# A change to a kernel

A Trainium2 kernel in raw Bass. Each change is traced through the code before it is run; then its result is given, and at the end why.

## The inputs

From the reference program:

~~~python
kernel_name = 'mk_xattn_ffn_d4_seqx_r8_9b6396'
~~~

The reference program's inputs, by name, type and shape:

~~~text
x: float32 [16, 128, 256]
ctx_512: float32 [16, 128, 64]
L0_xattn_Wc: float32 [256, 256]
L0_xattn_bc: float32 [256]
L0_ffn_router_w: float32 [2048, 256]
L0_ffn_router_b: float32 [2048]
L0_ffn_expert_w: float32 [8, 256, 256]
L0_ffn_expert_b: float32 [8, 256]
L1_xattn_Wq: float32 [2048, 256]
L1_xattn_w_kc_q: float32 [16, 128, 192]
L1_xattn_w_kc_kv: float32 [16, 128, 64]
L1_xattn_W_qr: float32 [16, 192, 64]
L1_xattn_W_kr: float32 [16, 64, 64]
L1_xattn_Wo: float32 [256, 2048]
L1_ffn_w_gate: float32 [704, 256]
L1_ffn_w_up: float32 [704, 256]
L1_ffn_w_down: float32 [256, 704]
L1_ffn_up_reorder_index: int32 [256]
L1_ffn_down_reorder_index: int32 [704]
L2_xattn_Wq: float32 [2048, 256]
L2_xattn_w_kc_q: float32 [16, 128, 192]
L2_xattn_w_kc_kv: float32 [16, 128, 64]
L2_xattn_W_qr: float32 [16, 192, 64]
L2_xattn_W_kr: float32 [16, 64, 64]
L2_xattn_Wo: float32 [256, 2048]
L2_ffn_gate_w: float32 [16, 256]
L2_ffn_u: float32 [1024, 256]
L2_ffn_g: float32 [1024, 256]
L2_ffn_d: float32 [256, 1024]
L3_xattn_Wq: float32 [256, 256]
L3_xattn_Wkv_expand: float32 [512, 64]
L3_xattn_Wout: float32 [256, 256]
L3_ffn_gate_w: float32 [256, 16]
L3_ffn_expert_bias: float32 [16]
L3_ffn_shared_gate_w: float32 [256, 128]
L3_ffn_shared_up_w: float32 [256, 128]
L3_ffn_shared_down_w: float32 [128, 256]
L3_ffn_experts_gate_up: float32 [16, 256, 256]
L3_ffn_experts_down: float32 [16, 128, 256]
~~~

## The kernel

This version passes the check below. Parts that the changes do not touch are left out, as marked.

~~~python
from contextlib import ExitStack
import numpy as np
import concourse.bass as bass
from concourse import mybir
F32 = mybir.dt.float32
BF16 = mybir.dt.bfloat16
I32 = mybir.dt.int32
ALU = mybir.AluOpType
ACT = mybir.ActivationFunctionType
AX = mybir.AxisListType
P = 128
TILES = 16
D = 256
KC = D // P
H = 16
DC = 64
# ... lines 17 to 84 left out
def first(i):
    return type(i) is int and i == 0
def last(i, ahead):
    return type(i) is int and i + ahead >= TILES
def row(t, i):
    return t[:, bass.ds(i, 1), :].rearrange("p a n -> p (a n)")
def cols(ap, n):
    return ap.rearrange("p (k a) -> p k a", a=1).to_broadcast([ap.shape[0], ap.shape[1], n])
def build(nc, ins, out, stop=99):
    ctx = ExitStack()
    with ctx:
        def sb(name, shape, dt=F32):
            return ctx.enter_context(nc.sbuf_tensor(name, shape, dt))
        scope, owned = [ctx], []
        def sems(prefix, names):
            made = {n: scope[-1].enter_context(nc.semaphore(prefix + "_" + n)) for n in names.split()}
            owned.extend(made.values())
            return made
        cat, cn = const_layout()
# ... lines 104 to 120 stand in the diff
        RS = sb("RS", [P, TILES])
        st6 = sb("st6", [P, 6])
        mv = sb("mv", [P, 2])
        vr = sb("vr", [P, 1])
        mhalf = sb("mhalf", [P, 1])
# ... lines 126 to 131 stand in the diff
        ps = ctx.enter_context(nc.psum_tensor("ps", [P, 8, 512], F32))
        def const(name, rows=P):
            o, w = cat[name]
            return C[0:rows, o:o + w]
        ident, ones, pair = const("ident"), const("ones"), const("pair")
        G = sems("g", "consts x ctx out half wl kv kvt kvs b w bs b3 one3")
# ... lines 138 to 140 left out
            def take(self, n, rows=P):
                a = arena[0:rows, self.at:self.at + n]
                self.at += n
                assert self.at <= ARN, self.at
                return a
        LN_STEPS = 1
        def norm_dve(dve, st, S, i, turned="xT"):
# ... lines 148 to 150 left out
            dve.sem_inc(S["seen"], 1)
            dve.bn_aggr(mv[:, :], st6[:, :]).then_inc(S["mv"], 1)
            dve.wait_ge(S["mv"], i + 1)
            dve.tensor_scalar(vr[:, :], mv[:, 1:2], EPS, None, ALU.add).then_inc(S["var"], 1)
            dve.wait_ge(S["rstd"], i + 1)
            if not first(i):
                dve.wait_ge(S[turned], i)
            dve.tensor_scalar(xn[:, :], xt, mv[:, 0:1], rstd[:, 0:1], ALU.subtract, ALU.mult).then_inc(S["xn"], 1)
        def norm_pool(pool, S, i):
            pool.wait_ge(S["var"], i + 1)
            pool.tensor_tensor(rstd[:, :], vr[:, :], mhalf[:, :], ALU.pow).then_inc(S["rstd"], 1)
        def norm_pe(pe, S, i):
            pe.wait_ge(S["xn"], i + 1)
            for c in range(KC):
                t = pe.transpose(ps[:, 4, c * P:(c + 1) * P], xn[:, c * P:(c + 1) * P], ident)
            t.then_inc(S["xT"], 1)
# ... lines 167 to 174 stand in the diff
                dve.tensor_reduce(mx[:, 4 * b:4 * b + 4], sc, AX.X, ALU.max).then_inc(S["mx"], 1)
# ... lines 176 to 194 stand in the diff
        def exp_act(act, S, i, scale, b):
            act.wait_ge(S["sub"], 4 * i + (b + 1))
            act.activation(prb[:, 4 * b:4 * b + 4, :], prb[:, 4 * b:4 * b + 4, :], ACT.Exp, scale=scale).then_inc(S["exp"], 1)
# ... lines 198 to 247 stand in the diff
            norm_dve(dve, None, S, 0)
            front(0)
            after(0)
            softmax_dve(dve, S, 0)
            norm_dve(dve, None, S, 1)
            front(1)
            with dve.Fori(0, LAST - 1) as i:
# ... lines 255 to 309 stand in the diff
                    early(i)
            norm_pe(pe, S, 0)
            begin(0)
            front(0)
            scores(0)
            norm_pe(pe, S, 1)
            begin(1)
            front(1)
            with pe.Fori(0, LAST - 1) as i:
# ... lines 319 to 331 stand in the diff
            kr = A.take(TILES * 2 * DC).rearrange("p (t n) -> p t n", t=TILES)
            t1 = A.take(TILES * DC).rearrange("p (t n) -> p t n", t=TILES)
            @block.sync
            def _(sp):
                sp.dma_start(C[:, :], ins["consts"]).then_inc(G["consts"], 16)
                sp.dma_start(CTX[:, :, :], ins["ctx"]).then_inc(G["ctx"], 16)
                sp.dma_start(X[:, :, :], ins["x"]).then_inc(G["x"], 16)
# ... lines 339 to 347 stand in the diff
                dve.wait_ge(G["consts"], 16)
                dve.wait_ge(G["ctx"], 16)
                hc = DC // 2
                def tab(name, a, b):
                    return const(name)[:, a:b].rearrange("p (a n) -> p a n", a=1).to_broadcast([P, TILES, b - a])
                st(dve.tensor_tensor(t1[:, :, 0:hc], CTX[:, :, hc:DC], tab("sink", 0, hc), ALU.mult))
                st(dve.tensor_tensor(t1[:, :, hc:DC], CTX[:, :, 0:hc], tab("sink", hc, DC), ALU.mult))
# ... lines 355 to 361 stand in the diff
                for q in range(4):
                    for k in range(4):
                        t = pe.transpose(ps[:, q, k * P:(k + 1) * P], kr[:, 4 * q + k, :], ident)
                    t.then_inc(G["kvt"], 1)
            @block.scalar
            def _(act):
                for q in range(4):
                    act.wait_ge(G["kvt"], q + 1)
# ... lines 370 to 376 stand in the diff
        parts = A.take(3 * N0 // P).bitcast(BF16).rearrange("p (k m n) -> p k m n", k=3, m=2)
        b3 = A.take(N0, 3).bitcast(BF16)
        ones3 = A.take(P // 2, 3).bitcast(BF16)
        AFTER_F0 = A.at
        def load_f0(sp):
            for m, n in enumerate(("b0r", "b0e")):
                sp.dma_start(b16[:, m, :], ins[n].rearrange("a (p n) -> (a p) n", p=P)).then_inc(G["b"], 16)
            for n, t in (("w0r", rw), ("w0e", ew)):
                sp.dma_start(t, ins[n]).then_inc(G["w"], 16)
            sp.wait_ge(G["bs"], 6)
            for k in range(3):
                for m in range(2):
                    sp.dma_start(b3[k:k + 1, m * N0:(m + 1) * N0].rearrange("a (p n) -> a p n", p=P),
                                 parts[:, k, m, :]).then_inc(G["b3"], 16)
        def split_bias(pool):
            st = Steps(pool, G["bs"])
            pool.memset(ones3, 1.0).then_inc(G["one3"], 1)
            pool.wait_ge(G["b"], 32)
# ... lines 395 to 397 left out
            pool.wait_ge(G["one3"], 1)
        def layer0_attn():
            S = sems("a0", NORM + " " + TAIL + " w kd pl vc seen2 xb")
            A = Arena()
# ... lines 402 to 408 stand in the diff
                def _(sp):
                    sp.dma_start(rep, ins["ctx_rep"]).then_inc(S["w"], 16)
                    sp.dma_start(wc, ins["w0c"]).then_inc(S["w"], 16)
                    sp.dma_start(bc, ins["b0c"]).then_inc(S["w"], 16)
                    load_f0(sp)
                @block.gpsimd
# ... lines 415 to 423 stand in the diff
                    def front(i):
# ... lines 425 to 436 stand in the diff
                    def keys(i):
# ... lines 438 to 444 stand in the diff
                    def scores(i):
                        pe.wait_ge(S["xnT"], i + 1)
# ... lines 447 to 463 stand in the diff
            def experts(n):
                return A.take(n * D).rearrange("p (e o) -> p e o", e=n)
            xTs = [xnT[:, :, :], A.take(KC * P).rearrange("p (c s) -> p c s", c=KC)]
            L = [b[:, :, :].rearrange("p h t -> p (h t)").rearrange("p (e o) -> p e o", e=E0) for b in (prb, prT)]
# ... lines 468 to 470 left out
            assert A0.at <= AFTER_A0
# ... lines 472 to 485 left out
            with nc.Block() as block:
                @block.gpsimd
                def _(pool):
                    def body(i, u):
# ... lines 490 to 494 left out
                        pool.sem_inc(S["pl"], 1)
                        pool.tensor_tensor(EX[u], L[u], bc(hi1, E0), ALU.subtract).then_inc(S["sub"], 1)
                        pool.wait_ge(S["ex"], i + 1)
                        pool.sem_inc(S["pl"], 1)
                        pool.tensor_tensor(df, df, ones[:, 0:1].to_broadcast([P, D]), ALU.add).then_inc(S["ex1"], 1)
                        pool.wait_ge(S["mask"], i + 1)
                        pool.wait_ge(S["exps"], i + 1)
                        pool.sem_inc(S["pl"], 1)
# ... lines 503 to 507 left out
                def _(pe):
                    pe.wait_ge(G["w"], 32)
                    pe.wait_ge(G["b3"], 96)
                    pe.wait_ge(G["one3"], 1)
# ... lines 512 to 526 left out
                    def logits(i, u):
                        pe.wait_ge(S["xnT"], i + 1)
                        def free(q):
                            if q and not first(i):
                                pe.wait_ge(S["lgs"], 4 * i + (q - 3))
                        maps(i, u, rw, 0, 0, free, S["lg"])
                    def outputs(i, u):
                        def free(q):
                            if not first(i):
                                pe.wait_ge(S["fin"], E0 * i + (2 * q + 2 - E0))
# ... lines 537 to 548 left out
                def _(act):
                    def columns(i, u):
                        act.wait_ge(S["xT"], i + 1)
                        act.activation(xTs[u], ps[:, 0, 0:KC * P].rearrange("p (c s) -> p c s", c=KC), ACT.Copy).then_inc(S["xnT"], 1)
                    def keep(i, u, q):
                        act.wait_ge(S["lg"], 4 * i + (q + 1))
                        if q == 0 and not (type(i) is int and i < 2):
                            act.wait_ge(S["me"], i - 1)
                            act.sem_inc(S["seen"], 1)
                        act.activation(L[u][:, 2 * q:2 * q + 2, :], ps[:, q, :].rearrange("p (e o) -> p e o", e=2), ACT.Copy).then_inc(S["lgs"], 1)
                    def body(i, u):
# ... lines 560 to 564 left out
                        act.wait_ge(S["sub"], i + 1)
# ... lines 566 to 577 left out
                def _(dve):
                    net = Steps(dve, S["net"], 9)
                    fin = Steps(dve, S["fin"], E0)
                    def norm(i):
# ... lines 582 to 584 left out
                        dve.sem_inc(S["seen"], 1)
                        dve.bn_aggr(mv[:, :], st6[:, :]).then_inc(S["mv"], 1)
                        dve.wait_ge(S["mv"], i + 1)
                        dve.tensor_scalar(vr[:, :], mv[:, 1:2], EPS, None, ALU.add).then_inc(S["var"], 1)
                    def normalise(i):
# ... lines 590 to 592 left out
                        dve.tensor_scalar(xn[:, :], row(X, i), mv[:, 0:1], rstd[:, 0:1], ALU.subtract, ALU.mult).then_inc(S["xn"], 1)
                    def two_largest(i, u):
# ... lines 595 to 604 left out
                        if not first(i):
                            dve.wait_ge(S["sub"], i)
# ... lines 607 to 629 left out
                    def body(i, u):
# ... lines 631 to 639 left out
                        dve.reciprocal(wt, df).then_inc(S["wt"], 1)
# ... lines 641 to 648 left out
        def latent_attn(layer):
            S = sems(f"a{layer}", NORM + " " + TAIL + " wr wv wkq wq f fs r rTs kc vc ql qp qs seen2")
            rot = layer == 2
            A = Arena()
            bf = A.take(8 * D)
            af = A.take(KC * H * 2 * HQ if rot else KC * H * DC)
            dm = A.take(2 * H * DC, HQ).rearrange("p (c h d) -> p c h d", c=2, h=H)
            keep = A.at
            wq = A.take(H * D).rearrange("p (h n) -> p h n", h=H)
            if rot:
                kq = A.take(H * 2 * HQ).rearrange("p (h q) -> p h q", h=H)
            else:
                kq = A.take(2 * H * P, HQ).rearrange("p (c h k) -> p c h k", c=2, h=H)
            wo = A.take(H * D).rearrange("p (h n) -> p h n", h=H)
            kv = A.take(H * DC).rearrange("p (h d) -> p h d", h=H)
# ... lines 664 to 670 stand in the diff
                def _(sp):
                    n = str(layer)
                    sp.dma_start(qr[0], ins[f"w{n}qr"][:, 0:8 * 2 * HQ]).then_inc(S["wr"], 16)
                    sp.dma_start(qr[1], ins[f"w{n}qr"][:, 8 * 2 * HQ:]).then_inc(S["wr"], 16)
                    sp.dma_start(kr, ins[f"w{n}kr"]).then_inc(S["wr"], 16)
                    sp.dma_start(kv, ins[f"w{n}kv"]).then_inc(S["wv"], 16)
                    sp.dma_start(wo, ins[f"w{n}o"]).then_inc(S["wv"], 16)
# ... lines 678 to 680 left out
                def _(pe):
                    pe.wait_ge(S["wr"], 48)
                    for c in range(2):
                        for h in range(H):
                            q = qr[h // 8].rearrange("p (h q) -> p h q", h=8)[:, h % 8, c * HQ:(c + 1) * HQ]
                            t = pe.matmul(ps[0:HQ, 2 * c + h // 8, (h % 8) * DC:(h % 8 + 1) * DC], q, kr[:, h, :], start=True, stop=True)
# ... lines 687 to 714 left out
                def _(act):
                    act.wait_ge(S["f"], 1)
                    act.activation(dm, ps[0:HQ, 0:4, :].rearrange("p (c b) (h d) -> p c (b h) d", c=2, d=DC), ACT.Copy).then_inc(S["fs"], 1)
                    act.wait_ge(S["f"], 2)
                    act.activation(bf.rearrange("p (b n) -> p b n", b=4), ps[:, 4:8, :], ACT.Copy).then_inc(S["fs"], 1)
                    if not rot:
                        act.wait_ge(S["f"], 3)
                        act.activation(mh, ps[:, 0:2, :].rearrange("p b (h d) -> p (b h) d", d=DC), ACT.Copy).then_inc(S["fs"], 1)
                        act.wait_ge(S["f"], 4)
                        act.activation(af.rearrange("p (b n) -> p b n", b=4), ps[:, 4:8, :], ACT.Copy).then_inc(S["fs"], 1)
                    else:
                        for q in range(KC * H // 2):
                            act.wait_ge(S["f"], 3 + q)
                            act.activation(af[:, q * 4 * HQ:(q + 1) * 4 * HQ], ps[:, q % 8, 0:4 * HQ], ACT.Copy).then_inc(S["fs"], 1)
# ... lines 729 to 731 left out
            G8 = H // 2
            with nc.Block() as block:
                @block.gpsimd
                def _(pool):
                    def front(i):
                        if not first(i):
                            pool.wait_ge(S["sc"], 4 * i)
                        pool.sem_inc(S["seen2"], 1)
                        pool.tensor_copy(kcur[:, 0:P], row(KVT, i)).then_inc(S["kc"], 1)
                        if rot:
                            for g in range(G8):
                                if g >= 2:
                                    pool.wait_ge(S["r"], G8 * i + (g - 1))
# ... lines 745 to 754 stand in the diff
                        if rot:
                            for g in range(G8):
                                q = ps[0:HQ, 4 + g % 2, :].rearrange("p (f k s) -> p f k s", f=2, k=2)
                                dve.wait_ge(S["ql"], G8 * i + (g + 1))
                                if g >= 2:
                                    dve.wait_ge(S["qs"], 2 * G8 * i + (2 * g - 2))
                                for f in range(2):
                                    dve.tensor_tensor(qc[:, g % 2, f, :, :], q[:, f, :, :], tab("cosq", f), ALU.mult)
                                    dve.tensor_tensor(qs[:, g % 2, 1 - f, :, :], q[:, 1 - f, :, :], tab("sinq", 1 - f), ALU.mult).then_inc(S["qp"], 1)
# ... lines 764 to 777 stand in the diff
                        if g >= 2:
                            pe.wait_ge(S["qp"], 2 * G8 * i + (2 * g - 2))
                        for f in range(2):
                            for k in range(2):
                                for c in range(KC):
                                    o = (c * H + 2 * g + k) * 2 * HQ + f * HQ
                                    t = pe.matmul(ps[0:HQ, 4 + g % 2, (2 * f + k) * P:(2 * f + k + 1) * P], af[:, o:o + HQ], xnT[:, c, :], start=(c == 0), stop=(c == KC - 1))
                        t.then_inc(S["ql"], 1)
                    def rotated(i, g):
                        for f in range(2):
                            pe.wait_ge(S["qs"], 2 * G8 * i + (2 * g + f + 1))
                            for k in range(2):
                                t = pe.matmul(ps[DC * k:DC * k + DC, 6 + g // 4, (g % 4) * P:(g % 4 + 1) * P], dm[:, f, 2 * g + k, :],
# ... lines 791 to 795 left out
                    def front(i):
                        if rot:
                            for g in range(1, G8):
                                queries(i, g)
                                rotated(i, g - 1)
                            rotated(i, G8 - 1)
                        else:
                            pe.wait_ge(S["xnT"], i + 1)
                            for q in range(2):
                                for k in range(4):
                                    for c in range(KC):
                                        m = 4 * q + k
                                        t = pe.matmul(ps[:, 5 + q, k * P:(k + 1) * P], af[:, c * 1024 + m * P:c * 1024 + (m + 1) * P], xnT[:, c, :],
                                                      start=(c == 0), stop=(c == KC - 1))
                                t.then_inc(S["r"], 1)
                    def scores(i):
# ... lines 812 to 830 stand in the diff
            A = Arena()
# ... lines 832 to 853 left out
            with nc.Block() as block:
# ... lines 855 to 859 left out
                def _(pool):
                    pool.wait_ge(S["idx"], 16)
                    for n, src in (("g", "w1gate"), ("u", "w1up")):
                        for c in range(FC1):
                            pool.indirect_dma_start(nat[n][:, c, :], None, ins[src], bass.IndirectOffsetOnAxis(ap=idx[:, c:c + 1], axis=0)).then_inc(S["ga"], 16)
# ... lines 865 to 913 left out
                def _(act):
                    for k, n in enumerate("dgu"):
# ... lines 916 to 918 left out
                        act.activation(ws[n], flat[:, 0:w], ACT.Copy).then_inc(S["bcs"], 1)
                        act.wait_ge(S["qT"], k + 1)
                        if n == "d":
                            act.activation(qT["d"][:, 0:FC1 - 1, :], psb[:, 0:(FC1 - 1) * D].rearrange("p (c n) -> p c n", n=D), ACT.Copy)
                            act.activation(qT["d"][0:FL1, FC1 - 1, :], psb[0:FL1, (FC1 - 1) * D:FC1 * D], ACT.Copy).then_inc(S["qTs"], 1)
                        else:
                            act.activation(qT[n], psb[:, 0:2048].rearrange("p (c n) -> p c n", c=2)[:, :, 0:FF1], ACT.Copy).then_inc(S["qTs"], 1)
                    act.wait_ge(S["qTs"], 3)
            with nc.Block() as block:
# ... lines 928 to 932 left out
                def _(dve):
# ... lines 934 to 960 left out
                    def result(i):
# ... lines 962 to 965 left out
                        dve.tensor_tensor(row(X, i), row(X, i), V[:, 0:D], ALU.add).then_inc(S["xo"], 1)
                        dve.wait_ge(S["xo"], i + 1)
                    def step(i):
                        gate_up(i)
                        if not first(i):
                            result(i - 1)
                        if not last(i, 1):
                            rows_in(i + 1)
                        hidden(i)
# ... lines 975 to 1087 left out
        def top_two(dve, st, Z, s1, s2, w, m1, m2, top):
            first = const("first").rearrange("p (a e) -> p a e", a=1).to_broadcast([P, TILES, E2])
# ... lines 1090 to 1099 left out
        def layer2_ffn():
            S = sems("f2", "seen bn mv var rstd xn xT xnT dve w xt lg lgs ex vt vts cnt gs q qs vm vmt vms rt rts g u rb sil ir o xo warm")
# ... lines 1102 to 1107 left out
            T, add = (A.take(1).bitcast(I32) for _ in range(2))
# ... lines 1109 to 1129 left out
            with nc.Block() as block:
# ... lines 1131 to 1136 left out
                def _(dve):
# ... lines 1138 to 1155 left out
                    with dve.Fori(0, DIGITS) as b:
# ... lines 1157 to 1161 left out
                        dve.tensor_reduce(cnt[:, 0:3], m3, AX.X, ALU.add).then_inc(S["cnt"], 1)
# ... lines 1163 to 1172 left out
                    dve.tensor_reduce(cnt[:, 1:2], eq, AX.X, ALU.add).then_inc(S["cnt"], 1)
# ... lines 1174 to 1187 left out
                def _(pe):
                    pe.wait_ge(S["vt"], 1)
                    pe.transpose(ps[:, 4, 0:P], m, ident).then_inc(S["vt"], 1)
# ... lines 1191 to 1197 left out
                    pe.transpose(ps[:, 4, P:2 * P], V, ident).then_inc(S["vmt"], 1)
# ... lines 1199 to 1202 left out
            with nc.Block() as block:
                @block.tensor
                def _(pe):
                    pe.wait_ge(S["w"], 64)
                    with pe.Fori(0, TILES // GT) as i:
# ... lines 1208 to 1219 left out
                        for k in range(GT):
                            if k >= 2:
                                pe.wait_ge(S["xo"], GT * i + (k - 1))
# ... lines 1223 to 1234 left out
                def _(dve):
                    st = Steps(dve, S["q"], 8)
                    with dve.Fori(0, TILES // GT) as i:
# ... lines 1238 to 1245 left out
                        for k in range(GT):
                            dve.wait_ge(S["o"], GT * i + (k + 1))
                            xk = X[:, bass.ds(i * GT + k, 1), :].rearrange("p a n -> p (a n)")
                            dve.tensor_tensor(xk, ps[:, 6 + k % 2, 0:D], xk, ALU.add).then_inc(S["xo"], 1)
                        dve.wait_ge(S["xo"], GT * i + GT)
                        st.end()
        def layer3_attn():
            S = sems("a3", "seen bn mv var rstd xn xT xnT sc dve " + TAIL + " w kd cc qk qks v vs on seen2")
            A = Arena()
            wq, wo = A.take(KC * D), A.take(KC * D)
            wk, wv = A.take(D, DC), A.take(D, DC)
            ct = A.take(TILES * P, DC).rearrange("p (t s) -> p t s", t=TILES)
            idb = A.take(P // 2).bitcast(BF16)
            cab = A.take(P).bitcast(BF16).rearrange("p (k t) -> p k t", k=2)
# ... lines 1260 to 1266 stand in the diff
                    for n, t in (("w3q", wq), ("w3o", wo), ("w3k", wk), ("w3v", wv), ("ctx_t", ct)):
# ... lines 1268 to 1294 stand in the diff
                        act.wait_ge(S["qk"], i + 1)
                        act.activation(qT, ps[:, 5, 0:KC * P].rearrange("p (c s) -> p c s", c=KC), ACT.Copy).then_inc(S["qks"], 1)
# ... lines 1297 to 1303 stand in the diff
                    pe.wait_ge(S["on"], 3)
                    def front(i):
                        pe.wait_ge(S["cc"], i + 1)
                        if not first(i):
                            pe.wait_ge(S["vs"], i)
                        pe.matmul(ps[:, 6, 0:D], ccur, wv, start=True, stop=True).then_inc(S["v"], 1)
                        pe.wait_ge(S["xnT"], i + 1)
                        for m in range(2):
                            for c in range(KC):
                                pe.matmul(ps[:, 5, m * P:(m + 1) * P], wq[:, c * D + m * P:c * D + (m + 1) * P], xnT[:, c, :], start=(c == 0), stop=(c == KC - 1))
                        for m in range(2):
                            t = pe.matmul(ps[:, 5, (2 + m) * P:(3 + m) * P], wk[:, m * P:(m + 1) * P], ccur, start=True, stop=True)
                        t.then_inc(S["qk"], 1)
                    def scores(i):
                        pe.wait_ge(S["qks"], i + 1)
# ... lines 1319 to 1326 stand in the diff
                                t = pe.matmul(o, idb, cab, start=False, stop=True)
# ... lines 1328 to 1336 stand in the diff
            gw = A.take(KC * E2)
            eb = A.take(E2)
# ... lines 1339 to 1348 left out
            with nc.Block() as block:
                @block.sync
                def _(sp):
                    for n, t in (("w3gate", gw), ("b3", eb), ("w3sgu", sgu), ("w3sd", sdn), ("w3gu", gu), ("w3dn", dn)):
                        src = ins[n]
                        if n == "b3":
                            src = src.to_broadcast([P, E2])
                        sp.dma_start(t, src).then_inc(S["w"], 16)
# ... lines 1357 to 1359 left out
            with nc.Block() as block:
                @block.scalar
                def _(act):
                    act.activation(LG, LG, ACT.Exp, scale=-1.0).then_inc(S["ex"], 1)
# ... lines 1364 to 1379 left out
            with nc.Block() as block:
                @block.tensor
                def _(pe):
                    pe.wait_ge(S["w"], 96)
                    def down(i, e):
                        pe.wait_ge(S["h"], NE * i + (e + 1))
                        if e >= 2:
                            pe.wait_ge(S["xo"], NE * i + (e - 1))
# ... lines 1388 to 1414 left out
                def _(dve):
                    def add(i, e):
                        dve.wait_ge(S["o"], NE * i + (e + 1))
                        if e >= 1:
                            dve.wait_ge(S["xo"], NE * i + e)
# ... lines 1420 to 1427 left out
                        t.then_inc(S["xo"], 1)
                    with dve.Fori(0, TILES // GT) as i:
# ... lines 1430 to 1438 left out
                        dve.wait_ge(S["xo"], NE * i + NE)
# ... lines 1440 to 1452 left out
        with nc.Block() as block:
            @block.sync
            def _(sp):
                sp.dma_start(out, X[:, :, :]).then_inc(G["out"], 16)
                sp.wait_ge(G["out"], 16)
STOP = 99
def kernel(**inputs):
# ... lines 1460 to 1498 left out
    ins = {k: nc.dram_tensor("in_" + k, v.shape, mybir.dt.from_np(v.dtype), kind="ExternalInput").ap() for k, v in a.items()}
# ... lines 1500 to 1503 left out
~~~

## The check

Each version is built for the chip and then run in the instruction-level simulator with its race detector on. The run must end, and the outputs must be finite and agree with the reference within bounds. A version can fail by a data race, a semaphore race, a deadlock, NaN or inf, wrong values, a read of memory that it has not written, or a refusal by the build. The simulator fills memory that was never written with NaN and refuses most reads of bytes that still belong to an earlier tile.

## Change 1, to the kernel above

~~~diff
--- before.py
+++ after.py
@@ -104,17 +104,17 @@
         X = sb("X", [P, TILES, D])
         C = sb("C", [P, cn])
         CTX = sb("CTX", [P, TILES, DC])
-        KVA = sb("KVA", [P, TILES, DC + 1])
+        KVA = sb("KVA", [P, TILES, DC])
         KVT = sb("KVT", [P, TILES, P])
         xn = sb("xn", [P, D])
         xnT = sb("xnT", [P, KC, P])
         prb = sb("prb", [P, H, P])
         prT = sb("prT", [P, H, P])
-        cN = sb("cN", [P, H * DC])
+        kfold = sb("kfold", [P, H * DC])
         cT = sb("cT", [P, H * DC])
         rT = sb("rT", [P, 8, P])
         kcur = sb("kcur", [P, 512])
-        vcur = sb("vcur", [P, H * 17])
+        vcur = sb("vcur", [P, H * 48])
         ST = sb("ST", [P, TILES, 6])
         MV = sb("MV", [P, TILES, 2])
         VR = sb("VR", [P, TILES])
@@ -126,6 +126,7 @@
         rstd = sb("rstd", [P, 1])
         warm = sb("warm", [P, 1])
         mx = sb("mx", [P, H])
+        sums = sb("sums", [P, H])
         rden = sb("rden", [P, H])
         ARN = 29000
         arena = sb("arena", [P, ARN])
@@ -167,8 +168,13 @@
         def norm_act(act, S, i):
             act.wait_ge(S["xT"], i + 1)
             act.activation(xnT[:, :, :], ps[:, 4, 0:KC * P].rearrange("p (c s) -> p c s", c=KC), ACT.Copy).then_inc(S["xnT"], 1)
-        TAIL = "mx sub exp prT prTs pv rden cN cT cTs o xo"
+        TAIL = "mx sub exp sum rden nrm prT prTs pv cTs o xo"
         def softmax_dve(dve, S, i):
+            def denominators(b):
+                dve.wait_ge(S["exp"], 4 * i + (b + 1))
+                dve.tensor_reduce(sums[:, 4 * b:4 * b + 4], prb[:, 4 * b:4 * b + 4, :], AX.X, ALU.add).then_inc(S["sum"], 1)
+                dve.wait_ge(S["sum"], 4 * i + (b + 1))
+                dve.reciprocal(rden[:, 4 * b:4 * b + 4], sums[:, 4 * b:4 * b + 4]).then_inc(S["rden"], 1)
             for b in range(4):
                 sc = ps[:, b, :].rearrange("p (k t) -> p k t", k=4)
                 dve.wait_ge(S["sc"], 4 * i + (b + 1))
@@ -176,19 +182,14 @@
                 dve.wait_ge(S["mx"], 4 * i + (b + 1))
                 dve.tensor_tensor(prb[:, 4 * b:4 * b + 4, :], sc, cols(mx[:, 4 * b:4 * b + 4], P),
                                   ALU.subtract).then_inc(S["sub"], 1)
-        def divide_dve(dve, S, i, w, cN_of):
+                if b:
+                    denominators(b - 1)
+            denominators(3)
+        def divide_pool(pool, S, i):
             for b in range(4):
-                pv = ps[:, b, 0:4 * w].rearrange("p (k d) -> p k d", k=4)
-                dve.wait_ge(S["pv"], 4 * i + (b + 1))
-                dve.reciprocal(rden[:, 4 * b:4 * b + 4].rearrange("p (k a) -> p k a", a=1), pv[:, :, w - 1:w]).then_inc(S["rden"], 1)
-                dve.wait_ge(S["rden"], 4 * i + (b + 1))
-                r = cols(rden[:, 4 * b:4 * b + 4], w - 1)
-                if w == 17:
-                    r = r.rearrange("p (c v) d -> p c v d", c=2)
-                    pv = pv.rearrange("p (c v) d -> p c v d", c=2)
-                    dve.tensor_tensor(cN_of(b), pv[:, :, :, 0:w - 1], r, ALU.mult).then_inc(S["cN"], 1)
-                else:
-                    dve.tensor_tensor(cN_of(b), pv[:, :, 0:w - 1], r, ALU.mult).then_inc(S["cN"], 1)
+                pool.wait_ge(S["rden"], 4 * i + (b + 1))
+                pool.tensor_tensor(prb[:, 4 * b:4 * b + 4, :], prb[:, 4 * b:4 * b + 4, :], cols(rden[:, 4 * b:4 * b + 4], P),
+                                   ALU.mult).then_inc(S["nrm"], 1)
         def add_out_dve(dve, S, i):
             dve.wait_ge(S["o"], i + 1)
             dve.tensor_tensor(row(X, i), ps[:, 7, 0:D], row(X, i), ALU.add).then_inc(S["xo"], 1)
@@ -198,50 +199,51 @@
         def prT_act(act, S, i, b):
             act.wait_ge(S["prT"], 4 * i + (b + 1))
             act.activation(prT[:, 4 * b:4 * b + 4, :], ps[:, b, :].rearrange("p (k t) -> p k t", k=4), ACT.Copy).then_inc(S["prTs"], 1)
-        def cT_act(act, S, i, n):
-            g = min(n, 4)
-            for q in range(n // g):
-                act.wait_ge(S["cT"], (n // g) * i + (q + 1))
-                act.activation(cT[:, q * g * P:(q + 1) * g * P], ps[:, 5 + q, 0:g * P], ACT.Copy).then_inc(S["cTs"], 1)
-        def weigh_pe(pe, S, i, w, v_of):
+        def cT_act(act, S, i, halves, w):
+            for q in range(halves):
+                act.wait_ge(S["pv"], halves * i + (q + 1))
+                act.activation(cT[:, q * w:(q + 1) * w], ps[:, 5 + q, 0:w], ACT.Copy).then_inc(S["cTs"], 1)
+        def weigh_pe(pe, S, i, free, value):
             def turn(b):
-                pe.wait_ge(S["exp"], 4 * i + (b + 1))
+                pe.wait_ge(S["nrm"], 4 * i + (b + 1))
                 for k in range(4):
                     t = pe.transpose(ps[:, b, k * P:(k + 1) * P], prb[:, 4 * b + k, :], ident)
                 t.then_inc(S["prT"], 1)
             turn(0)
+            if not last(i, 1):
+                free(i + 1)
             for b in range(4):
                 if b < 3:
                     turn(b + 1)
                 pe.wait_ge(S["prTs"], 4 * i + (b + 1))
-                for k in range(4):
-                    t = pe.matmul(ps[:, b, k * w:(k + 1) * w], prT[:, 4 * b + k, :], v_of(b, k), start=True, stop=True)
-                t.then_inc(S["pv"], 1)
-        def project_pe(pe, S, i, n, wout, free=None, between=None):
-            g = min(n, 4)
-            if free is not None:
-                free()
-            for q in range(n // g):
-                pe.wait_ge(S["cN"], 4 * i + (4 if n == 2 else 2 * q + 2))
-                for k in range(g):
-                    c = q * g + k
-                    t = pe.transpose(ps[:, 5 + q, k * P:(k + 1) * P], cN[:, c * P:(c + 1) * P], ident)
-                t.then_inc(S["cT"], 1)
+                value(b)
+        def narrow_value(pe, S, stationary):
+            def value(b):
+                for c in range(2):
+                    for v in range(2):
+                        t = pe.matmul(ps[32 * b:32 * b + 32, 5, c * P:(c + 1) * P], stationary(c, b, v), prT[:, 4 * b + 2 * c + v, :],
+                                      start=(v == 0), stop=(v == 1))
+                if b == 3:
+                    t.then_inc(S["pv"], 1)
+            return value
+        def project_pe(pe, S, i, halves, n, wout, between=None):
             if between is not None:
                 between()
-            for q in range(n // g):
-                pe.wait_ge(S["cTs"], (n // g) * i + (q + 1))
+            if not first(i):
+                pe.wait_ge(S["xo"], i)
+            g = n // halves
+            for q in range(halves):
+                pe.wait_ge(S["cTs"], halves * i + (q + 1))
                 for k in range(g):
                     c = q * g + k
                     t = pe.matmul(ps[:, 7, 0:D], cT[:, c * P:(c + 1) * P], wout[:, c * D:(c + 1) * D],
                                   start=(c == 0), stop=(c == n - 1))
             t.then_inc(S["o"], 1)
         LAST = TILES - 1
-        def attn_vector(dve, S, front, after, w, cN_of):
+        def attn_vector(dve, S, front, after):
             def step(i):
                 if not last(i, 2):
                     norm_dve(dve, None, S, i + 2)
-                divide_dve(dve, S, i, w, cN_of)
                 after(i + 1)
                 softmax_dve(dve, S, i + 1)
                 add_out_dve(dve, S, i)
@@ -255,55 +257,57 @@
                 step(i)
                 front(i + 2)
             step(LAST - 1)
-            divide_dve(dve, S, LAST, w, cN_of)
             add_out_dve(dve, S, LAST)
             dve.wait_ge(S["xo"], TILES)
-        def gpsimd_order(pool, S, front, dst, src):
-            def values(i):
-                pool.wait_ge(S["pv"], 4 * i)
-                pool.sem_inc(S["seen2"], 1)
-                pool.tensor_copy(dst, row(src, i)).then_inc(S["vc"], 1)
+        def attn_gpsimd(pool, S, early, values, front):
             norm_pool(pool, S, 0)
+            early(0)
+            values(0)
             front(0)
-            pool.tensor_copy(dst, src[:, 0, :]).then_inc(S["vc"], 1)
+            divide_pool(pool, S, 0)
             norm_pool(pool, S, 1)
+            early(1)
             front(1)
             with pool.Fori(0, LAST - 1) as i:
                 norm_pool(pool, S, i + 2)
+                early(i + 2)
                 values(i + 1)
+                divide_pool(pool, S, i + 1)
                 front(i + 2)
             values(LAST)
-        def attn_scalar(act, S, front, scale, n, keys=lambda i: None):
+            divide_pool(pool, S, LAST)
+        def copy_values(pool, S, halves, dst, src):
+            def values(i):
+                if not first(i):
+                    pool.wait_ge(S["pv"], halves * i)
+                    pool.sem_inc(S["seen2"], 1)
+                pool.tensor_copy(dst, row(src, i)).then_inc(S["vc"], 1)
+            return values
+        def attn_scalar(act, S, front, scale, halves, w, keys=lambda i: None):
             def weigh(i):
-                prT_act(act, S, i, 0)
+                for b in range(4):
+                    prT_act(act, S, i, b)
+                cT_act(act, S, i, halves, w)
+            def exponentials(i, then):
+                exp_act(act, S, i, scale, 0)
+                exp_act(act, S, i, scale, 1)
+                then()
                 exp_act(act, S, i, scale, 2)
-                prT_act(act, S, i, 1)
                 exp_act(act, S, i, scale, 3)
-                prT_act(act, S, i, 2)
-                prT_act(act, S, i, 3)
-            def step(i):
-                weigh(i)
-                exp_act(act, S, i + 1, scale, 0)
-                exp_act(act, S, i + 1, scale, 1)
-                if not last(i, 2):
-                    norm_act(act, S, i + 2)
-                cT_act(act, S, i, n)
-                if not last(i, 2):
-                    keys(i + 2)
-            norm_act(act, S, 0)
-            keys(0)
+            def normalised(i):
+                norm_act(act, S, i)
+                keys(i)
+            normalised(0)
             front(0)
-            exp_act(act, S, 0, scale, 0)
-            exp_act(act, S, 0, scale, 1)
-            norm_act(act, S, 1)
-            keys(1)
+            exponentials(0, lambda: normalised(1))
             front(1)
             with act.Fori(0, LAST - 1) as i:
-                step(i)
+                weigh(i)
+                exponentials(i + 1, lambda: normalised(i + 2))
                 front(i + 2)
-            step(LAST - 1)
+            weigh(LAST - 1)
+            exponentials(LAST, lambda: None)
             weigh(LAST)
-            cT_act(act, S, LAST, n)
         def attn_tensor(pe, S, front, scores, weigh, project, early=None):
             def begin(i):
                 if early is not None:
@@ -319,13 +323,13 @@
                 weigh(i)
                 scores(i + 1)
                 norm_pe(pe, S, i + 2)
-                project(i, True, lambda: begin(i + 2))
+                project(i, lambda: begin(i + 2))
                 front(i + 2)
             weigh(LAST - 1)
             scores(LAST)
-            project(LAST - 1, True, None)
+            project(LAST - 1, None)
             weigh(LAST)
-            project(LAST, False, None)
+            project(LAST, None)
         NORM = "bn seen mv var rstd xn xT xnT sc dve"
         with nc.Block() as block:
             A = Arena()
@@ -339,9 +343,8 @@
             @block.gpsimd
             def _(pool):
                 pool.memset(mhalf[:, :], -0.5).then_inc(G["half"], 1)
-                pool.memset(KVA[:, :, DC:DC + 1], 1.0).then_inc(G["half"], 1)
                 pool.memset(warm[:, :], 0.0).then_inc(G["half"], 1)
-                pool.wait_ge(G["half"], 3)
+                pool.wait_ge(G["half"], 2)
             @block.vector
             def _(dve):
                 st = Steps(dve, G["kv"])
@@ -355,7 +358,7 @@
                 st(dve.tensor_tensor(kr[:, :, 0:DC], CTX[:, :, :], tab("cosk", 0, DC), ALU.mult))
                 st(dve.tensor_tensor(kr[:, :, 0:DC], kr[:, :, 0:DC], t1, ALU.add))
                 st(dve.tensor_copy(kr[:, :, DC:2 * DC], kr[:, :, 0:DC]))
-                st(dve.tensor_copy(KVA[:, :, 0:DC], kr[:, :, 0:DC]))
+                st(dve.tensor_copy(KVA[:, :, :], kr[:, :, 0:DC]))
             @block.tensor
             def _(pe):
                 pe.wait_ge(G["kv"], 6)
@@ -370,7 +373,7 @@
                     act.activation(KVT[:, 4 * q:4 * q + 4, :], ps[:, q, :].rearrange("p (k t) -> p k t", k=4), ACT.Copy).then_inc(G["kvs"], 1)
                 act.wait_ge(G["kvs"], 4)
         N0 = E0 * D
-        AFTER_A0 = 6200
+        AFTER_A0 = 7940
         A = Arena(AFTER_A0)
         rw, ew = A.take(KC * N0), A.take(KC * N0)
         b16 = A.take(2 * N0 // P).rearrange("p (m n) -> p m n", m=2)
@@ -402,7 +405,7 @@
             wc = A.take(KC * D)
             bc = A.take(D)
             rep = A.take(KC * TILES * P).rearrange("p (c t s) -> p c t s", c=KC, t=TILES)
-            va = A.take(TILES * 68).rearrange("p (t n) -> p t n", t=TILES)
+            va = A.take(TILES * 4 * 48).rearrange("p (t n) -> p t n", t=TILES)
             kd = kcur[:, :].rearrange("p (c v s) -> p c v s", c=2, v=2)
             with nc.Block() as block:
                 @block.sync
@@ -415,9 +418,10 @@
                 def _(pool):
                     v4 = va.rearrange("p t (g n) -> p t g n", g=4)
                     pool.wait_ge(G["ctx"], 16)
-                    pool.memset(v4[:, :, :, 16:17], 1.0).then_inc(S["pl"], 1)
+                    pool.memset(va, 0.0).then_inc(S["pl"], 1)
+                    pool.wait_ge(S["pl"], 1)
                     for g in range(4):
-                        pool.tensor_copy(v4[:, :, g, 0:16], CTX[:, :, 16 * g:16 * g + 16]).then_inc(S["pl"], 1)
+                        pool.tensor_copy(v4[:, :, g, 16:32], CTX[:, :, 16 * g:16 * g + 16]).then_inc(S["pl"], 1)
                     pool.wait_ge(S["pl"], 5)
                     split_bias(pool)
                     pool.wait_ge(S["w"], 48)
@@ -425,12 +429,11 @@
                         pool.wait_ge(S["xn"], i + 1)
                         pool.sem_inc(S["seen2"], 1)
                         pool.tensor_tensor(row(X, i), row(X, i), bc, ALU.add).then_inc(S["xb"], 1)
-                    gpsimd_order(pool, S, front, vcur[:, 0:68], va)
+                    attn_gpsimd(pool, S, lambda i: None, copy_values(pool, S, 1, vcur[:, 0:4 * 48], va), front)
                 @block.vector
                 def _(dve):
                     dve.wait_ge(G["x"], 16)
-                    cN_v = cN[:, 0:D].rearrange("p (c j v d) -> p c j v d", c=2, j=4, v=2)
-                    attn_vector(dve, S, lambda i: None, lambda i: dve.wait_ge(S["xb"], i + 1), 17, lambda b: cN_v[:, :, b, :, :])
+                    attn_vector(dve, S, lambda i: None, lambda i: dve.wait_ge(S["xb"], i + 1))
                 @block.scalar
                 def _(act):
                     act.wait_ge(S["w"], 48)
@@ -438,7 +441,7 @@
                         src = rep[:, :, bass.ds(i, 1), :].rearrange("p c a s -> p c (a s)")
                         for v in range(2):
                             act.activation(kd[:, :, v, :], src, ACT.Copy, scale=pair[:, v:v + 1]).then_inc(S["kd"], 1)
-                    attn_scalar(act, S, lambda i: None, 0.25, 2, keys)
+                    attn_scalar(act, S, lambda i: None, 0.25, 1, D, keys)
                 @block.tensor
                 def _(pe):
                     pe.wait_ge(S["w"], 48)
@@ -447,17 +450,17 @@
                         pe.wait_ge(S["kd"], 2 * i + 2)
                         for j in range(4):
                             r = slice(32 * j, 32 * j + 32)
-                            if not first(i):
-                                pe.wait_ge(S["cN"], 4 * i + (j - 3))
                             for c in range(2):
                                 t = pe.matmul(ps[:, j, c * 256:(c + 1) * 256], xnT[r, c, :],
                                               kcur[r, c * 256:(c + 1) * 256], start=True, stop=True)
                             t.then_inc(S["sc"], 1)
+                    def stationary(c, b, v):
+                        g = (8 * c + 2 * b) // 4
+                        return vcur[:, 48 * g + 16 * (1 - v):48 * g + 16 * (1 - v) + 32]
                     def weigh(i):
                         pe.wait_ge(S["vc"], i + 1)
-                        weigh_pe(pe, S, i, 17,
-                                 lambda j, k: vcur[:, 17 * ((8 * (k // 2) + 2 * j) // 4):17 * ((8 * (k // 2) + 2 * j) // 4) + 17])
-                    attn_tensor(pe, S, lambda i: None, scores, weigh, lambda i, free, between: project_pe(pe, S, i, 2, wc))
+                        weigh_pe(pe, S, i, lambda i: None, narrow_value(pe, S, stationary))
+                    attn_tensor(pe, S, lambda i: None, scores, weigh, lambda i, between: project_pe(pe, S, i, 1, 2, wc))
         def layer0_ffn():
             S = sems("f0", "bn seen mv var rstd xn xT xnT lg lgs net m1 d ex sub exps me mask ex1 wt fin ce eo xo pl")
             A = Arena(AFTER_F0)
@@ -664,7 +667,7 @@
             pflat = prb[:, :, :].rearrange("p h t -> p (h t)")
             pflat2 = prT[:, :, :].rearrange("p h t -> p (h t)")
             qr = [pflat[0:DC, 0:8 * 2 * HQ], pflat2[0:DC, 0:8 * 2 * HQ]]
-            kr = cN[0:DC, :].rearrange("p (h d) -> p h d", h=H)
+            kr = kfold[0:DC, :].rearrange("p (h d) -> p h d", h=H)
             mh = cT[:, :].rearrange("p (h d) -> p h d", h=H)
             with nc.Block() as block:
                 @block.sync
@@ -745,10 +748,9 @@
                                 for f in range(2):
                                     pool.wait_ge(S["qp"], 2 * G8 * i + (2 * g + f + 1))
                                     pool.tensor_tensor(qr2[:, g % 2, f, :, :], qc[:, g % 2, f, :, :], qs[:, g % 2, 1 - f, :, :], ALU.add).then_inc(S["qs"], 1)
-                    gpsimd_order(pool, S, front, vcur[:, 0:DC + 1], KVA)
+                    attn_gpsimd(pool, S, lambda i: None, copy_values(pool, S, 2, vcur[:, 0:DC], KVA), front)
                 @block.vector
                 def _(dve):
-                    cN_v = cN[:, :].rearrange("p (a k v d) -> p a k v d", a=2, k=4, v=2)
                     def tab(name, f):
                         return const(name, HQ)[:, f * P:(f + 1) * P].rearrange("p (a s) -> p a s", a=1).to_broadcast([HQ, 2, P])
                     def front(i):
@@ -764,14 +766,14 @@
                         else:
                             dve.wait_ge(S["r"], 2 * i + 2)
                             dve.tensor_copy(rT[:, 4:8, :], ps[:, 6, :].rearrange("p (m s) -> p m s", m=4)).then_inc(S["rTs"], 1)
-                    attn_vector(dve, S, front, lambda i: None, DC + 1, lambda b: cN_v[:, b // 2, :, b % 2, :])
+                    attn_vector(dve, S, front, lambda i: None)
                 @block.scalar
                 def _(act):
                     def front(i):
                         for q in range(2 if rot else 1):
                             act.wait_ge(S["r"], G8 * i + (4 * q + 4) if rot else 2 * i + 1)
                             act.activation(rT[:, 4 * q:4 * q + 4, :], ps[:, (6 if rot else 5) + q, :].rearrange("p (m s) -> p m s", m=4), ACT.Copy).then_inc(S["rTs"], 1)
-                    attn_scalar(act, S, front, 1.0, 8)
+                    attn_scalar(act, S, front, 1.0, 2, 512)
                 @block.tensor
                 def _(pe):
                     def queries(i, g):
@@ -812,19 +814,22 @@
                         pe.wait_ge(S["rTs"], 2 * i + 2)
                         pe.wait_ge(S["kc"], i + 1)
                         for a in range(2):
-                            if not first(i):
-                                pe.wait_ge(S["cN"], 4 * i + (2 * a - 2))
                             for k in range(4):
                                 for v in range(2):
                                     r = slice(DC * v, DC * v + DC)
                                     t = pe.matmul(ps[:, 2 * a + v, k * P:(k + 1) * P], rT[r, 4 * a + k, :], kcur[r, 0:P], start=True, stop=True)
                                     if k == 3:
                                         t.then_inc(S["sc"], 1)
+                    def value(b):
+                        r = slice(DC * (b % 2), DC * (b % 2) + DC)
+                        t = pe.matmul(ps[r, 5 + b // 2, :], vcur[:, 0:DC], prT[:, 4 * b:4 * b + 4, :].rearrange("p k t -> p (k t)"), start=True, stop=True)
+                        if b % 2:
+                            t.then_inc(S["pv"], 1)
                     def weigh(i):
                         pe.wait_ge(S["vc"], i + 1)
-                        weigh_pe(pe, S, i, DC + 1, lambda b, k: vcur[:, 0:DC + 1])
+                        weigh_pe(pe, S, i, lambda n: pe.wait_ge(S["rTs"], 2 * n + 2), value)
                     attn_tensor(pe, S, front, scores, weigh,
-                                lambda i, free, between: project_pe(pe, S, i, 8, bf, (lambda: pe.wait_ge(S["rTs"], 2 * i + 4)) if free else None, between),
+                                lambda i, between: project_pe(pe, S, i, 2, 8, bf, between),
                                 first_queries if rot else None)
         def layer1_ffn():
             S = sems("f1", NORM + " warm dve2 idx wd ga pq qT qTs dg bc bcs ax xq xqT xqTs gu sgu sil ts tq tT tTs o xo rq hq rs")
@@ -1260,7 +1265,7 @@
             qT = A.take(KC * P).rearrange("p (c s) -> p c s", c=KC)
             kd = kcur[:, :].rearrange("p (c v s) -> p c v s", c=2, v=2)
             ccur = rT[0:DC, 0, :]
-            v17 = vcur[:, :].rearrange("p (h n) -> p h n", h=H)
+            v48 = vcur[:, :].rearrange("p (h n) -> p h n", h=H)
             with nc.Block() as block:
                 @block.sync
                 def _(sp):
@@ -1268,27 +1273,25 @@
                         sp.dma_start(t, ins[n]).then_inc(S["w"], 16)
                 @block.gpsimd
                 def _(pool):
-                    pool.memset(v17[:, :, 16:17], 1.0).then_inc(S["on"], 1)
+                    pool.memset(vcur[:, :], 0.0).then_inc(S["on"], 1)
                     pool.wait_ge(S["w"], 80)
-                    def front(i):
-                        norm_pool(pool, S, i)
+                    def context(i):
                         if not first(i):
                             pool.wait_ge(S["qk"], i)
                             pool.sem_inc(S["seen2"], 1)
                         pool.tensor_copy(ccur, row(ct, i)).then_inc(S["cc"], 1)
-                    front(0)
-                    with pool.Fori(0, TILES - 1) as i:
-                        front(i + 1)
+                    attn_gpsimd(pool, S, context, lambda i: None, lambda i: None)
                 @block.vector
                 def _(dve):
                     dve.tensor_copy(idb, ident).then_inc(S["on"], 1)
                     dve.tensor_copy(cab, const("causal").rearrange("p (a t) -> p a t", a=1).to_broadcast([P, 2, P])).then_inc(S["on"], 1)
-                    cN_v = cN[:, 0:D].rearrange("p (c j v d) -> p c j v d", c=2, j=4, v=2)
                     dve.wait_ge(S["on"], 3)
                     def after(i):
+                        if not first(i):
+                            dve.wait_ge(S["pv"], i)
                         dve.wait_ge(S["v"], i + 1)
-                        dve.tensor_copy(v17[:, :, 0:16], ps[:, 6, 0:D].rearrange("p (h n) -> p h n", h=H)).then_inc(S["vs"], 1)
-                    attn_vector(dve, S, lambda i: None, after, 17, lambda b: cN_v[:, :, b, :, :])
+                        dve.tensor_copy(v48[:, :, 16:32], ps[:, 6, 0:D].rearrange("p (h n) -> p h n", h=H)).then_inc(S["vs"], 1)
+                    attn_vector(dve, S, lambda i: None, after)
                 @block.scalar
                 def _(act):
                     def front(i):
@@ -1297,7 +1300,7 @@
                         for v in range(2):
                             act.activation(kd[:, :, v, :], ps[:, 5, KC * P:2 * KC * P].rearrange("p (c s) -> p c s", c=KC), ACT.Copy,
                                            scale=pair[:, v:v + 1]).then_inc(S["kd"], 1)
-                    attn_scalar(act, S, front, 0.25, 2)
+                    attn_scalar(act, S, front, 0.25, 1, D)
                 @block.tensor
                 def _(pe):
                     pe.wait_ge(S["w"], 80)
@@ -1319,8 +1322,6 @@
                         pe.wait_ge(S["kd"], 2 * i + 2)
                         for j in range(4):
                             r = slice(32 * j, 32 * j + 32)
-                            if not first(i):
-                                pe.wait_ge(S["cN"], 4 * i + (j - 3))
                             for c in range(2):
                                 o = ps[:, j, c * 256:(c + 1) * 256]
                                 pe.matmul(o, qT[r, c, :], kcur[r, c * 256:(c + 1) * 256], start=True, stop=False)
@@ -1328,9 +1329,10 @@
                             t.then_inc(S["sc"], 1)
                     def weigh(i):
                         pe.wait_ge(S["vs"], i + 1)
-                        weigh_pe(pe, S, i, 17, lambda j, k: v17[:, 8 * (k // 2) + 2 * j + k % 2, :])
+                        weigh_pe(pe, S, i, lambda n: pe.wait_ge(S["kd"], 2 * n + 2),
+                                 narrow_value(pe, S, lambda c, b, v: v48[:, 8 * c + 2 * b + v, 16 * (1 - v):16 * (1 - v) + 32]))
                     attn_tensor(pe, S, front, scores, weigh,
-                                lambda i, free, between: project_pe(pe, S, i, 2, wo, (lambda: pe.wait_ge(S["kd"], 2 * i + 4)) if free else None, between))
+                                lambda i, between: project_pe(pe, S, i, 1, 2, wo, between))
         def layer3_ffn():
             S = sems("f3", "seen bn mv var rstd xn xT xnT dve w xt lg lgs ex g u sil h o xo warm")
             A = Arena()
~~~

### Trace

1. The diff in order, what each hunk touches:
 - Buffers: `KVA` loses its ones column, `cN` becomes `kfold`, `vcur` grows from 272 to 768 words, and `sums` is new.
 - `TAIL` and `softmax_dve`: semaphores `sum`, `rden`, `nrm`; the vector queue now reduces `prb` and takes reciprocals. `divide_dve` becomes `divide_pool` on `prb`.
 - `cT_act`, `weigh_pe`, `narrow_value`, `project_pe`: banks 5, 6, 7; semaphores `pv`, `cTs`, `xo`; `cN`/`cT` semaphores go.
 - `attn_vector`, `attn_gpsimd`, `copy_values`, `attn_scalar`, `attn_tensor`: queue orders.
 - Setup: `half` counts to 2; `KVA` copy.
 - Layer 0: `AFTER_A0` 7940, `va` at 48 per group.
 - Latent layers: `kr` on `kfold`, `value` into banks 5 and 6. Layer 3: `v48`, `free` on `kd`.

2. Space. Layer 0 takes `wc` 512, `bc` 256, `rep` 2*16*128 = 4096 and `va` 16*192 = 3072 words, 7936 in all against `AFTER_A0 = 7940`. The named buffers grow by 496 + 16 - 16 words, about 2 KiB per partition. The arena after `AFTER_F0` shifts by 1740 words; the takes of the layer 0 FFN that would decide against 29000 are left out.

3. Padded values. Is every byte of `va` written before `copy_values` reads it? `pool.memset(va, 0.0)` increments `pl`, `pool.wait_ge(S["pl"], 1)` follows, then four copies fill 16:32, and `pool.wait_ge(S["pl"], 5)` closes it. The layer 3 `memset` of all of `vcur` counts into `on`, and DVE waits `on` 3 before its copies.

4. Head placement in `narrow_value`. For v=0 the stationary columns are 16..47 of a group, values then zeros; for v=1 they are 0..31, zeros then values. Output rows 32b+16v+d and chunk c match the removed order `p (c j v d)`, and `prT` index 4b+2c+v matches the score bank's k. Each accumulating pair ends before the next `start`; the quadrants differ across b. The Trainium skill's PSUM page has a `start` clear only bits, not data, over bank × written quadrants, so finished sums stay. The latent `value` puts b in rows 64*(b%2) and bank 5+b//2, which matches the old (a k v d) order.

5. Banks 0 to 3 lost their `cN` waits. Can `scores(i+1)` overwrite a bank that ScalarE still reads? `weigh_pe` has waited `prTs` up to 4i+4 before it, so all four `prT_act` reads are over. The same chain protects `prb`: the DVE subtraction of i+1 waits for `sc`, which PE posts after the transposes of i; the skill's TensorE page states that MATMULs complete in program order.

6. Banks 5 and 6 in the latent layers and layer 3. Do `value` writes hit unread front results? At i=0, `free(1)` waits `rTs` 4 or `kd` 4, so tile 1's results in the banks that `value` writes have been copied out. At i=14 it waits for tile 15; at 15 there is no further front. The next front comes after `project`, which has waited for `cTs`. Bank 7 has `pe.wait_ge(S["xo"], i)`. These accesses are ordered.

7. The GpSimd operands, among them `prb`, `rden`, `vcur`, `KVA` and `va`, are all SBUF, so the rule against PSUM on that engine is kept. In `divide_pool`, does the write race ScalarE's exponential? `rden` follows `exp` on DVE, so the order holds.

8. Queue orders for the first tiles in layer 0, with all counts at 0. PE runs `norm_pe(0)`, `begin(0)`, `front(0)`, `scores(0)`, and then `norm_pe(pe, S, 1)`, which has `pe.wait_ge(S["xn"], 2)`. DVE runs `norm_dve(0)`, `front(0)`, `after(0)`, all of `softmax_dve(dve, S, 0)`, and only then `norm_dve(dve, None, S, 1)`. GpSimd runs `norm_pool(0)`, `values(0)`, `front(0)`, `divide_pool(0)`, `norm_pool(1)`. ScalarE runs `normalised(0)`, `front(0)`, `exponentials(0, lambda: normalised(1))`.

9. Does the new softmax still come to its end for tile 0? PE posts `sc` to 4. DVE subtracts bank 0 (`sub`=1) and bank 1 (`sub`=2), then `denominators(0)` waits `exp` ≥ 1. ScalarE gives `exp`=1 and `exp`=2. DVE subtracts bank 2 (`sub`=3), `denominators(1)` waits `exp` ≥ 2 and passes, bank 3 follows (`sub`=4), and `denominators(2)` waits `exp` ≥ 3.

10. Who raises `exp` to 3? In `exponentials(0, ...)` the third call sits after `then()`. Here `then` is `normalised(1)`, whose `norm_act` begins with `act.wait_ge(S["xT"], i + 1)`, that is `xT` ≥ 2. Only `norm_pe(1)` brings `xT` to 2, and it waits for `xn` ≥ 2. That increment ends `norm_dve(1)`, behind `softmax_dve(0)` in the DVE stream. The ring is closed: DVE waits for `exp` 3, ScalarE for `xT` 2, PE for `xn` 2, and `xn` 2 needs DVE past `denominators(2)`.

11. Could another line break the ring? `xT`, `xn` and `exp` each have one incrementing site in the attention code, once per tile for the first two, once per bank for the last. GpSimd is also held: `divide_pool(0)` gets `rden` 1 and 2, then waits for 3, ahead of `norm_pool(1)`. The old softmax never waited for `exp`, so the same ScalarE position of the tile 1 norm was harmless. In the loop the ring does not arise, since `step(i)` puts `norm_dve(i + 2)` ahead of `softmax_dve(i + 1)`; the middle trip i=6 has `xn` 9 issued before softmax 7. The call for the last tile, after the loop, has an empty `then`. Only the prologue is caught, but it is always run.

12. The forecast weighs a certain stop in layer 0's first tile against nothing else found. It depends on counts alone, not on timing, so every schedule reaches it. Space after `AFTER_F0` is undecidable from the printed lines and carries little weight. The expected outcome is a deadlock before any output is written.

Verdict before the run: it deadlocks (chance of passing: 3 in 100).

### Result

The version deadlocked.

~~~text
DeadlockException: Deadlock detected!
simulate(): machine quiescent with 22 timeline(s) still parked — deadlock:
  core 0 I-176: parked on SemWait { wait: SyncWait { sync_type: semaphore, id: 128, ant_name: Some("a0_rden"), wait_mode: sem_ge_imm, wait_value: Some(3), wait_reg: None }, receive_overhead_ns: 35 }
  core 0 I-285: parked on SemWait { wait: SyncWait { sync_type: semaphore, id: 126, ant_name: Some("a0_exp"), wait_mode: sem_ge_imm, wait_value: Some(3), wait_reg: None }, receive_overhead_ns: 7 }
  core 0 I-430: parked on SemWait { wait: SyncWait { sync_type: semaphore, id: 120, ant_name: Some("a0_xT"), wait_mode: sem_ge_imm, wait_value: Some(2), wait_reg: None }, receive_overhead_ns: 8 }
[cut]
~~~

## Trying a fix

Steps 8 to 11 found this ring: I-285 is the vector wait `a0_exp` 3, I-430 ScalarE's `a0_xT` 2, I-176 GpSimd's `a0_rden` 3. The message is cut after these. ScalarE must finish tile 0's exponentials before `normalised(1)`; moving `norm_dve(1)` alone leaves GpSimd blocking `rstd`.

~~~diff
--- before.py
+++ after.py
@@ -300,5 +300,6 @@
             normalised(0)
             front(0)
-            exponentials(0, lambda: normalised(1))
+            exponentials(0, lambda: None)
+            normalised(1)
             front(1)
             with act.Fori(0, LAST - 1) as i:
~~~

All four `exp` counts of tile 0 now depend only on `sub`, so `rden` reaches 4, `norm_pool(1)` runs and `xn` 2 follows. No count or space changes, and the shared prologue is cured for every attention layer. The loop orders `norm_dve(i + 2)` before `softmax_dve(i + 1)`, so it stays open. The remaining risk is a race or wrong value that the early stop hid, in the loops or later layers. Chance of passing: 86 in 100.

The patched version passed the check.

The run confirms that the patch cures the ring in the simulator, without undoing the change; it was not run on a chip. "ScalarE must" is too strong: `norm_dve(1)` ahead of `softmax_dve(0)`, with `norm_pool(1)` ahead of `divide_pool(0)`, would also open the ring.

## Why change 1 failed

The rule is that an engine's queue runs in order, so a wait may not stand ahead of work that the increment it waits for depends on, directly or through other queues. It comes from the code's own waits and the message. The old `softmax_dve` had no `exp` wait, so `norm_act(1)` before the last two exponentials was harmless there. A chip would hang too (not run): the Trainium skill's page on debugging hangs names an unsatisfiable set of semaphore waits as a usual cause.

The trace in hindsight. Steps 8 to 10 decided it and hold: they put the four queues side by side for tile 0 and closed the ring. The message also bears out what step 11 predicted for GpSimd.

Step 2 left the space after `AFTER_F0` open because those takes are left out; the run got past the build, which settles it. Step 11's claim that the loop is safe, and the orderings of steps 5 and 6, were not tested by the failing run, but the patched version keeps those lines and passes the simulator.

To carry over. When a change adds a wait on another engine's result to one queue, follow the prologue's calls on every queue separately from the loop's, and check that the increment waited for is not queued behind a wait that needs something the waiting queue issues later.
